# A change to a kernel

A Trainium2 kernel in raw Bass. Each change is traced through the code before it is run; then its result is given, and at the end why.

## The inputs

The reference program's inputs, by name, type and shape:

~~~text
x: float32 [1250, 768]
src: int32 [20000]
dst: int32 [20000]
L0_gnn_W1: float32 [1024, 768]
L0_gnn_att_src1: float32 [8, 128]
L0_gnn_att_dst1: float32 [8, 128]
L0_gnn_b1: float32 [1024]
L0_gnn_W2: float32 [768, 1024]
L0_gnn_att_src2: float32 [1, 768]
L0_gnn_att_dst2: float32 [1, 768]
L0_gnn_b2: float32 [768]
L0_mix_ln1_g: float32 [768]
L0_mix_ln1_b: float32 [768]
L0_mix_qkv_w: float32 [768, 2304]
L0_mix_qkv_b: float32 [2304]
L0_mix_w_orf: float32 [12, 64, 384]
L0_mix_proj_w: float32 [768, 768]
L0_mix_proj_b: float32 [768]
L0_mix_ln2_g: float32 [768]
L0_mix_ln2_b: float32 [768]
L0_mix_fc1_w: float32 [768, 3072]
L0_mix_fc1_b: float32 [3072]
L0_mix_fc2_w: float32 [3072, 768]
L0_mix_fc2_b: float32 [768]
L0_ffn_P: float32 [8, 768, 16]
L0_ffn_C: float32 [8, 64, 16]
L0_ffn_W1: float32 [8, 64, 16, 32]
L0_ffn_b1: float32 [8, 64, 32]
L0_ffn_W2: float32 [8, 64, 32, 16]
L0_ffn_b2: float32 [8, 64, 16]
L0_ffn_G1: float32 [128, 256]
L0_ffn_g1b: float32 [256]
L0_ffn_G2: float32 [256, 768]
L0_ffn_g2b: float32 [768]
L1_gnn_W1: float32 [768, 768]
L1_gnn_a_src1: float32 [8, 96]
L1_gnn_a_dst1: float32 [8, 96]
L1_gnn_b1: float32 [768]
L1_gnn_W2: float32 [768, 768]
L1_gnn_a_src2: float32 [1, 768]
L1_gnn_a_dst2: float32 [1, 768]
L1_gnn_b2: float32 [768]
L1_mix_W_qkv: float32 [768, 2304]
L1_mix_W_proj: float32 [768, 768]
L1_mix_b_proj: float32 [768]
L1_mix_gamma: float32 [768]
L1_mix_beta: float32 [768]
L1_mix_random_features: float32 [256, 64]
L1_ffn_w_in: float32 [512, 768]
L1_ffn_g_in: float32 [768]
L1_ffn_w_out: float32 [768, 256]
L1_ffn_g_out: float32 [256]
~~~

## The kernel

This version passes the check below. Parts that the changes do not touch are left out, as marked.

~~~python
from contextlib import ExitStack, contextmanager
import numpy as np
import concourse.bass as bass
from concourse import mybir
F32 = mybir.dt.float32
BF16 = mybir.dt.bfloat16
F32R = mybir.dt.float32r
F16 = mybir.dt.float16
I32 = mybir.dt.int32
I16 = mybir.dt.int16
ACT = mybir.ActivationFunctionType
ALU = mybir.AluOpType
# ... lines 13 to 15 left out
D = 768
NT = 10
TP = N // NT
KB = D // 128
HEADS = 12
HD = D // HEADS
HP = HEADS // 2
CHUNKS = [(0, 512), (512, 512), (1024, N - 1024)]
# ... lines 24 to 29 left out
ES, ER, EM, EH = 8, 16, 64, 32
EJ = EM * EH // 128
NPART = [(0, 0), (1, 0), (0, 1), (1, 1), (2, 0), (0, 2)]
LOGGED = (1, 3, 5, 7)
PLAIN = tuple(t for t in range(NT) if t not in LOGGED)
EXTRA = 128
RELEASED, RELEASED_AT = {}, []
def new_semaphore(nc, name):
    num = min(nc.free_semaphores, key=lambda n: (RELEASED.get(n, -1), n))
    return nc.alloc_semaphore(name, num=num)
class Stage:
    def __init__(self, nc, name):
        self.nc, self.name, self.sems = nc, name, []
# ... lines 43 to 45 left out
    def sb(self, name, shape, dt=F32):
        return self.ctx.enter_context(self.nc.sbuf_tensor(f"{self.name}_{name}", shape, dt))
    def ps(self, name, shape, dt=F32):
        return self.ctx.enter_context(self.nc.psum_tensor(f"{self.name}_{name}", shape, dt))
    def sem(self, name):
        s = new_semaphore(self.nc, f"{self.name}_{name}")
        self.sems.append(s)
        return s
# ... lines 54 to 60 left out
class Chain:
    def __init__(self, eng, sem, base=0):
        self.eng, self.sem, self.base, self.n = eng, sem, base, 0
    def done(self, ins):
        self.n += 1
        return ins.then_inc(self.sem, 1)
    def wait(self):
        self.eng.wait_ge(self.sem, self.base + self.n)
# ... lines 69 to 71 left out
def tokens(ap2d):
    return ap2d.rearrange("(t p) d -> p t d", p=TP)
def move_rows(eng, to, of, sem):
    eng.dma_start(to[0:ROWS], of[0:ROWS]).then_inc(sem, 16)
    eng.dma_start(to[ROWS:TP], of[ROWS:TP]).then_inc(sem, 16)
# ... lines 77 to 84 left out
    for _ in range(n):
        pe.matmul(bank[:, 0:256].rearrange("p (a n) -> p a n", a=2), ident[:], ident[:].unsqueeze(1).to_broadcast([128, 2, 128]),
                  start=True, stop=True)
class Edges:
    COLS, SLOTS = 8, 2
    def __init__(self, nc, sb, keys_d, adj_flat):
        self.nc, self.keys_d, self.adj_flat = nc, keys_d, adj_flat
        self.chunks = EC // self.COLS
        self.zero = sb("edge_zero", [TP, N // 2])
        self.key = sb("edge_key", [TP, EC])
        self.keys = sb("edge_keys", [TP, self.SLOTS, self.COLS * TP])
        self.weight = sb("edge_weight", [TP, TP], BF16)
        self.spare = sb("edge_spare", [TP, 1])
        self.off, self.val = sb("edge_off", [TP, EC], I32), sb("edge_val", [TP, EC])
        self.cleared = new_semaphore(nc, "edge_cleared")
        self.keys_ld = [new_semaphore(nc, f"edge_keys_ld{u}") for u in range(self.SLOTS)]
        self.cleared_n = 0
# ... lines 102 to 115 left out
    def __init__(self, nc, name, sb):
        self.room = sb(f"{name}_room", [128, NT * D])
        self.x = self.room[0:TP, :].rearrange("p (t d) -> p t d", t=NT)
        self.stored, self.stored_n = new_semaphore(nc, f"{name}_stored"), 32 * (NT // 2)
class EdgeCounts:
    def __init__(self, S, edges):
        self.edges, cols = edges, edges.COLS
        self.keys, self.keys_ld = edges.keys, edges.keys_ld
        self.total = S.sb("total", [TP, 2, cols])
        self.offset = S.sb("offset", [TP, 2, cols])
        self.summed, self.placed, self.ready = S.sem("edge_summed"), S.sem("edge_placed"), S.sem("edge_ready")
        self.added = [S.sem("added0"), S.sem("added1")]
        S.sems.append(edges.cleared)
        S.sems.extend(edges.keys_ld)
    def load(self, sp, k, u):
        sp.wait_ge(self.summed, (k - self.edges.SLOTS + 1) * self.edges.COLS)
        self.edges.load_keys(sp, k, u)
    def count(self, dve, k, u, nth):
        edges, cols = self.edges, self.edges.COLS
        own = bass.ds(k * cols, cols)
# ... lines 136 to 182 left out
        x_ld, gains_ld, low_ld, loaded = [S.sem(f"x_ld{g}") for g in range(pairs)], S.sem("gains_ld"), S.sem("low_ld"), S.sem("loaded")
# ... lines 184 to 333 left out
    def __init__(self, nc, name, sb, w_d):
        self.w, self.w_d = sb(f"{name}_w", [128, 2, KB, 128]), w_d
        self.loaded = new_semaphore(nc, f"{name}_first_ld")
    def load(self, sp):
        for k, c in enumerate((0, D)):
            sp.dma_start(self.w[:, k], kblocks(self.w_d)[:, :, c:c + 128]).then_inc(self.loaded, 16)
def performer_stage(nc, name, ident, y_parts, first, w_d, bias_cols, vbias_d, feat_d, per_head, m, scale, eps, out_d, edges=None, late=None, scan=None):
    mb_n = m // 128
    per = 512 // m
# ... lines 343 to 353 left out
    with Stage(nc, name) as S:
# ... lines 355 to 380 left out
        w_ld, w_high, w_split, o_st = S.sem("w_ld"), S.sem("w_high"), S.sem("w_split"), S.sem("o_st")
# ... lines 382 to 396 left out
        with nc.Block(no_gpsimd_drain=True) as block:
# ... lines 398 to 419 left out
                def store(g):
                    sp.wait_ge(o_kept, g * 4 + 5)
                    move_rows(sp, tokens(out_d)[:, :, bass.ds(g * 128, 128)], o[:], o_st)
# ... lines 423 to 465 left out
                def values(i, split):
                    g = i * 2
                    pe.wait_ge(w_split, split)
                    if not isinstance(i, int):
                        pe.wait_ge(exp_done, g * units + 1)
                    for t in range(NT):
                        if t >= 4 and t % 2 == 0:
                            pe.wait_ge(lo_done, g * 6 + 3 + t // 2 - 1)
                        for kb in range(KB):
                            for n, (yp, wp) in enumerate(passes):
                                ins = pe.matmul(wide[0:TP, phi_banks[t // 2], t % 2 * 256:t % 2 * 256 + 256],
                                                y_parts[yp][:, kb, t * TP:(t + 1) * TP], v_parts[wp][:, :, kb, :],
                                                start=(kb == 0 and n == 0), stop=(kb == KB - 1 and n == 2))
                        if t % 2 == 1:
                            ins.then_inc(v_proj, 1)
# ... lines 481 to 640 left out
            def _(dve):
# ... lines 642 to 658 left out
                def keep_values(i, first_bank=0, end=NT // 2):
                    for b in range(first_bank, end):
                        dve.wait_ge(v_proj, i * 5 + b + 1)
                        got = wide[0:TP, phi_banks[b], :].rearrange("p (t x c) -> p t x c", t=2, x=4)
                        to = v[:, 2 * b:2 * b + 2, :, 0:HD]
# ... lines 664 to 800 left out
class Shifts:
    def __init__(self, S, ident, heads, a_s, a_d, mx, a_s08, a_s02, shift_d, tps):
        self.ident, self.heads, self.shift_d, self.tps = ident, heads, shift_d, tps
        self.cols = a_s, a_d, mx, a_s08, a_s02
        self.m = S.sb("m", [TP, heads, NT])
        self.shift = S.sb("shift", [TP, 2, heads, NT])
        self.rows = S.sb("shift_rows", [heads * NT, 2, TP])
        self.chain, self.ready = S.sem("shift_chain"), S.sem("shift_ready")
        self.turned, self.kept, self.stored = S.sem("shift_turned"), S.sem("shift_kept"), S.sem("shift_stored")
    def make(self, dve):
        a_s, a_d, mx, a_s08, a_s02 = self.cols
        m, shift = self.m, self.shift
        steps_done = Chain(dve, self.chain)
        steps_done.done(dve.tensor_tensor(mx[:], mx[:], a_d[:], ALU.add))
        steps_done.done(dve.tensor_scalar(a_s02[:], a_s[:], 0.2, None, ALU.mult))
        steps_done.done(dve.tensor_scalar(a_s08[:], a_s[:], 0.8, None, ALU.mult))
        steps_done.wait()
        steps_done.done(dve.scalar_tensor_tensor(out=m[:], in0=mx[:], scalar=0.2, in1=mx[:], op0=ALU.mult, op1=ALU.max))
        steps_done.wait()
        dve.tensor_tensor(shift[:, 0], a_d[:], m[:], ALU.subtract).then_inc(self.ready, 1)
        dve.scalar_tensor_tensor(out=shift[:, 1], in0=a_d[:], scalar=0.2, in1=m[:],
                                 op0=ALU.mult, op1=ALU.subtract).then_inc(self.ready, 1)
# ... lines 823 to 827 left out
    def keep(self, dve):
        for r in range(2):
            dve.wait_ge(self.turned, r + 1)
            dve.tensor_copy(self.rows[:, r, :], self.tps(r)[0:self.heads * NT, 0:TP]).then_inc(self.kept, 1)
    def store(self, sp):
        sp.wait_ge(self.kept, 2)
        sp.dma_start(self.shift_d[:, 0:self.heads * N].rearrange("r (a n) -> a r n", n=TP), self.rows[:]).then_inc(self.stored, 16)
class FirstShift:
    def __init__(self, nc, name, sh, shift_d):
        self.sh, self.shift_d = sh, shift_d
        self.loaded = [new_semaphore(nc, f"{name}_first_sh_ld{u}") for u in range(2)]
    def load(self, sp):
# ... lines 840 to 849 stand in the diff
    first_of = {t0: p for p, (t0, _) in enumerate(pieces)}
    half = D // 2
    turns = [("a", 0)]
# ... lines 853 to 857 left out
    with Stage(nc, name) as S:
# ... lines 859 to 875 left out
        split, full_ready = S.sem("split"), S.sem("full_ready")
        xn_ld, x_ld = ([S.sem(f"{s}{p}") for p in range(len(pieces))] for s in ("xn_ld", "x_ld"))
        a_ld = [S.sem(f"a_ld{t}") for t in range(NT)]
        w_ld, bias_ld = [S.sem(f"w_ld{kb}") for kb in range(KB)], S.sem("bias_ld")
        centred = S.sem("centred")
        w_high, w_split, a_high, a_split = (S.sem(s) for s in ("w_high", "w_split", "a_high", "a_split"))
        rows_ld, chain = S.sem("rows_ld"), S.sem("chain")
# ... lines 883 to 889 stand in the diff
        shifts = Shifts(S, ident, *shift_of, lambda r: tps[:, r, KB * 128:KB * 128 + 128]) if shift_of is not None else None
        with nc.Block(no_gpsimd_drain=True) as block:
            @block.sync
            def _(sp):
                def load_tiles(to, src_d, sem, p):
                    tiles = slice(*pieces[p])
                    move_rows(sp, to[:, tiles, :], tokens(src_d)[:, tiles, :], sem[p])
                def load_a(t):
                    move_rows(sp, a[:, t, :], attn_d[t * TP:(t + 1) * TP, :], a_ld[t])
                def load_w(kb):
                    sp.dma_start(w[:, kb, :], w_d[kb * 128:(kb + 1) * 128, :]).then_inc(w_ld[kb], 16)
# ... lines 901 to 916 left out
                if shifts is not None:
                    shifts.store(sp)
                load_tiles(h, xn_d, xn_ld, 1)
                sp.wait_ge(w_split, KB)
                load_tiles(x, x_d, x_ld, 1)
                for t in range(5, NT):
                    load_a(t)
                load_tiles(h, xn_d, xn_ld, 2)
                load_tiles(x, x_d, x_ld, 2)
# ... lines 926 to 933 stand in the diff
                        move_rows(sp, tokens(sum_d)[:, t - 1:t + 1, :], late.tiles[:], late.stored)
# ... lines 935 to 942 stand in the diff
                    n = nth[kind, t]
                    if kind == "y":
                        pe.wait_ge(normed, t + 1)
# ... lines 946 to 959 left out
                for t in range(NT):
# ... lines 961 to 965 left out
                    for kb in range(KB):
                        if t == 0:
                            pe.wait_ge(w_split, kb + 1)
# ... lines 969 to 1029 left out
            def _(dve):
# ... lines 1031 to 1063 left out
                def total(t):
# ... lines 1065 to 1068 left out
                    else:
# ... lines 1070 to 1073 left out
                        to = late.tiles[:, t - NT + 2, :] if late is not None and t >= NT - 2 else x[:, t, :]
# ... lines 1075 to 1103 left out
def fc1_stage(nc, ident, yT, w_d, bias_cols, hidden, mask_d, rows_d, mx, next_cols, next_d, counts_d, logs_d):
# ... lines 1105 to 1109 left out
    with Stage(nc, "fc1") as S:
# ... lines 1111 to 1115 left out
        w_ld = [S.sem("w_ld0"), S.sem("w_ld1")]
        bias_ld, w_high, w_split, done, kept = (S.sem(s) for s in ("bias_ld", "w_high", "w_split", "done", "kept"))
        scan = MaxScan(S, mask_d, rows_d, 8, mx, room)
        next_st = S.sem("next_st")
        counts, log, absent = S.sb("counts", [TP, N], I16), S.sb("log", [TP, N]), S.sb("absent", [TP, N])
        counts_ld, at_least_one, absent_set, logged, log_ready, log_st = (S.sem(s) for s in (
            "counts_ld", "at_least_one", "absent_set", "logged", "log_ready", "log_st"))
        with nc.Block(no_gpsimd_drain=True) as block:
            @block.sync
            def _(sp):
                sp.dma_start(bias[:], bias_cols).then_inc(bias_ld, 16)
                def load(g, u):
                    sp.dma_start(w[:, u], kblocks(w_d)[:, :, bass.ds(g * 128, 128)]).then_inc(w_ld[u], 16)
# ... lines 1129 to 1230 left out
class LateSums:
    SLOTS = 4
    def __init__(self, nc, acc):
        self.acc = acc
        self.stored = [new_semaphore(nc, f"late_sums_st{u}") for u in range(self.SLOTS)]
    def wait(self, sp):
        for u in range(self.SLOTS):
            sp.wait_ge(self.stored[u], 32 * len(range(u, NT, self.SLOTS)))
def fc2_stage(nc, hidden, w_d, bias_d, more_bias_d, sum_d, ahead, ident, shift_of, first, late, expert_parts):
    groups = [(0, 4), (4, 3), (7, 3)]
    kb_n = 4 * KB
    steps = [(g, k) for g in range(len(groups)) for k in range(kb_n)]
    WR, HL, AS = 4, 3, LateSums.SLOTS
    wide, half = 4 * TP, D // 2
    with Stage(nc, "fc2") as S:
# ... lines 1246 to 1251 left out
        w_ld = [S.sem(f"w_ld{u}") for u in range(WR)]
        acc_ld = [S.sem(f"acc_ld{u}") for u in range(AS)]
        bias_ld, bias_ready, based, ahead_ld = (S.sem(s) for s in ("bias_ld", "bias_ready", "based", "ahead_ld"))
        w_high, w_split, x_high, x_split, step_done, o_done, summed = (S.sem(s) for s in (
# ... lines 1256 to 1263 left out
        def wait_step(eng, i):
            g, k = steps[i]
            if k == kb_n - 1:
                eng.wait_ge(o_done, sum(groups[g]))
            else:
                eng.wait_ge(step_done, g * (kb_n - 1) + k + 1)
        with nc.Block(no_gpsimd_drain=True) as block:
            @block.sync
            def _(sp):
                def load_acc(t):
                    if t >= AS:
                        sp.wait_ge(stored[t % AS], 32 * (t // AS))
                    move_rows(sp, acc[:, t % AS, :], sum_d[t * TP:(t + 1) * TP, :], acc_ld[t % AS])
                def store(t):
                    sp.wait_ge(summed, t + 1)
                    move_rows(sp, sum_d[t * TP:(t + 1) * TP, :], acc[:, t % AS, :], stored[t % AS])
                for i, (g, k) in enumerate(steps):
                    if i >= WR:
# ... lines 1282 to 1290 stand in the diff
                        move_rows(sp, more[:], row_bcast(more_bias_d, TP), bias_ld)
                    if i == kb_n + WR:
                        sp.wait_ge(x_split, kb_n)
                    if i >= kb_n + WR and i % 4 == 0 and i // 4 - KB - 1 < len(ahead):
                        move_rows(sp, *ahead[i // 4 - KB - 1], ahead_ld)
                    if i == 42:
                        shifts.store(sp)
# ... lines 1298 to 1300 left out
                    if k == 6 and g:
                        for t in range(sum(groups[g - 1]) - groups[g - 1][1], sum(groups[g - 1])):
                            store(t)
# ... lines 1304 to 1306 left out
                for t in range(groups[-1][0], NT):
                    store(t)
                sp.wait_ge(shifts.stored, 16)
                sp.wait_ge(ahead_ld, 32 * len(ahead))
# ... lines 1311 to 1317 stand in the diff
                for i, (g, k) in enumerate(steps):
                    t0, tn = groups[g]
                    u = i % HL
# ... lines 1321 to 1325 left out
                    pe.wait_ge(w_split, i + 1)
# ... lines 1327 to 1343 left out
            def _(act):
                for i, (g, k) in enumerate(steps):
# ... lines 1346 to 1349 left out
                    act.copy(x_hi[:, u, 0:tn * TP], rows_of(g, k)).then_inc(x_high, 1)
                    act.wait_ge(w_ld[i % WR], 16 * (i // WR + 1))
                    act.copy(w_hi[:, u, :], w[:, i % WR, :]).then_inc(w_high, 1)
# ... lines 1353 to 1389 left out
class Counts:
    SLOTS = 3
    def __init__(self, adj_d, mask_d, counts_d):
        self.adj_d, self.mask_d, self.counts_d = adj_d, mask_d, counts_d
def gat_project_stage(nc, name, ident, x_d, k, act_kind, bias_d, w_d, heads, width, asrc_d, adst_d, h, a_s, a_d, rows_d,
                      ahead=(), h_d=None, ternary=None, edges=None, first=None, ready=None):
    kb_n = k // 128
# ... lines 1397 to 1399 left out
    hh = max(heads // 2, 1)
    with Stage(nc, name) as S:
# ... lines 1402 to 1415 left out
        ahead_ld, h_st = S.sem("ahead_ld"), S.sem("h_st")
# ... lines 1417 to 1419 left out
        if ready is None:
            w_ld = [S.sem(f"w_ld{u}") for u in range(ws)]
        else:
            w_ld = ready[1].loaded
            S.sems.extend(w_ld)
        w_high, w_split, x_high = S.sem("w_high"), S.sem("w_split"), S.sem("x_high")
# ... lines 1426 to 1429 left out
        if edges is not None:
            slots = edges.SLOTS
            adj = S.sb("adj", [TP, slots, 2, N])
            mask = S.sb("mask", [TP, NT, N], BF16)
            counts = S.sb("counts", [TP, N], I16)
# ... lines 1435 to 1743 left out
class Ternary:
    def __init__(self, win_d, wout_d, rounded_d, wmean):
        self.weights = ((win_d, KB, 2 * wout_d.shape[0]), (wout_d, wout_d.shape[0] // 128, D))
        self.rounded_d, self.wmean = rounded_d, wmean
class BitRows:
    def __init__(self, sb, ternary, gin_d):
        self.weights, self.wmean, self.rounded_d = ternary.weights, ternary.wmean, ternary.rounded_d
        self.gin_d = gin_d
        self.quantised = [sb(f"w{k}q", [128, kb_n, cols], BF16) for k, (_, kb_n, cols) in enumerate(self.weights)]
        self.q = sb("q", [TP, NT, D], BF16)
        self.amax = sb("amax", [TP, NT])
class MaxScan:
    def __init__(self, S, mask, rows_d, heads, mx, room=None, slots=2, base=0):
        self.base = base
        self.rows_d, self.heads, self.mx, self.slots = rows_d, heads, mx, slots
        self.mask_d = None if len(mask.shape) == 3 else mask
        if room is not None:
            self.mask, self.row, self.sums = room
        else:
            self.mask = mask if self.mask_d is None else S.sb("mask", [TP, NT, N], BF16)
            self.row = S.sb("row", [TP, slots, N])
            self.sums = S.sb("sums", [TP, 2, N], BF16)
        self.top = S.sb("top", [TP, 2, NT])
        self.mask_ld, self.row_ld = S.sem("mask_ld"), [S.sem("row_ld0"), S.sem("row_ld1")]
        self.top_done, self.scanned, self.paced = S.sem("top_done"), S.sem("scanned"), S.sem("paced")
    def load(self, eng):
        for hd in range(self.heads):
            u = hd % self.slots
            if hd >= self.slots:
                eng.wait_ge(self.top_done, (hd - self.slots + 1) * NT)
            move_rows(eng, self.row[:, u, :], row_bcast(self.rows_d[hd * N:(hd + 1) * N], TP), self.row_ld[u])
            if hd == 0 and self.mask_d is not None:
                move_rows(eng, self.mask[:], tokens(self.mask_d), self.mask_ld)
# ... lines 1777 to 1781 left out
    def tiles(self, dve, hd, u, d0, d1):
        for d in range(d0, d1):
            dve.tensor_tensor_reduce(self.sums[:, d % 2, :], self.mask[:, d, :], self.row[:, u, :], 1.0, NEG,
# ... lines 1785 to 1787 left out
                dve.nop().then_inc(self.paced, 1)
    def finish(self, dve, hd, u):
        dve.tensor_copy(self.mx[:, bass.ds(hd, 1), :], self.top[:, u:u + 1, :]).then_inc(self.scanned, 1)
    def head(self, dve, hd, u, n):
# ... lines 1792 to 1798 stand in the diff
    PR, LEAD = NT // 2, 5
    np_, nl = len(PLAIN), len(LOGGED)
    order = [0, 2, 1, 4, 3, 6, 5, 8, 7, 9]
    pos = {s: k for k, s in enumerate(order)}
    with Stage(nc, name) as S:
        h = S.sb("h", [TP, NT, heads, w])
# ... lines 1805 to 1809 left out
        o = [S.sb("o", [TP, NT, per]), ahead.last]
        ops = S.ps("ops", [128, 2, 4, 512])
        sh_ld, o_st = first.loaded, [S.sem("o_st0"), S.sem("o_st1")]
        S.sems.extend(first.loaded)
        if late is not None:
# ... lines 1815 to 1820 stand in the diff
        def wait_weights(eng, hd, s):
            if s in LOGGED:
                eng.wait_ge(p_logged, hd * nl + nl + LOGGED.index(s) + 1)
            else:
                eng.wait_ge(p_done, hd * np_ + np_ + PLAIN.index(s) + 1)
        with nc.Block(no_gpsimd_drain=True) as block:
            @block.sync
            def _(sp):
                for u in range(2):
                    sp.nop().then_inc(o_st[u], 32)
                def load(hd, u):
                    for r in range(2):
# ... lines 1833 to 1855 stand in the diff
                    sp.wait_ge(late.stored, 32)
                for u in range(2):
                    sp.wait_ge(o_st[u], 32 * (heads // 2) + 32 - 32 * u)
            @block.gpsimd
            def _(pool):
                def mask(hd):
                    for n, s in enumerate(LOGGED):
                        pool.wait_ge(u_done, hd * NT + s + 1)
                        for r0, r1 in ((0, ROWS), (ROWS, TP)):
                            pool.dma_start(e[r0:r1, s, :], logs_d[n, r0:r1, :], accum_op=ALU.add).then_inc(masked[n], 16)
# ... lines 1866 to 1868 left out
            def _(act):
                def keep_out(hd, u, t):
                    b = t // 3
                    if t == 0:
                        act.wait_ge(rden_ready, hd + 1)
                        act.wait_ge(o_st[u], (hd - u) * 16 + 32)
                    act.activation(o[u][:, t, :], ops[0:TP, u, b, t % 3 * w:t % 3 * w + per], ACT.Copy,
                                   scale=rden[:, t:t + 1]).then_inc(o_kept, 1)
                def body(hd, last=None):
                    for k, s in enumerate(order):
                        if s in LOGGED:
                            act.wait_ge(masked[LOGGED.index(s)], hd * 32 + 32)
                            act.wait_ge(p_used, hd * NT + pos[s] + PR + 1)
                            act.activation(p[:, pos[s] % PR, :], e[:, s, :], ACT.Exp,
                                           bias=a_s02[:, bass.ds(hd, 1), s]).then_inc(p_logged, 1)
                        else:
                            act.wait_ge(u_done, hd * NT + s + 1)
                            act.activation(e[:, s, :], e[:, s, :], ACT.Exp,
                                           bias=a_s02[:, bass.ds(hd, 1), s]).then_inc(e_done, 1)
# ... lines 1888 to 1900 left out
            def _(dve):
# ... lines 1902 to 1924 left out
                def weights(hd, u, last=None, more=True):
                    for s in range(NT):
                        if s == 3 and last is not None:
                            scales(*last)
                        if isinstance(hd, int) and hd == 0:
                            for n in begin[s]:
                                ahead_of(hd, u, n, more)
                        else:
                            ahead_of(hd, u, s + LEAD, more)
# ... lines 1934 to 1939 stand in the diff
                with dve.Fori(0, heads // 2 - 1) as i:
                    for u in range(2):
                        weights(i * 2 + u + 1, 1 - u, (i * 2 + u, u))
                weights(heads - 1, 1, (heads - 2, 0), more=False)
                scales(heads - 1, 1)
            @block.tensor
            def _(pe):
# ... lines 1947 to 1961 left out
                pe.wait_ge(o_kept, heads * NT + NT)
                keep_warm(pe, ops[:, 0, 0, :], ident, 6)
class OneHeadIn:
    def __init__(self, nc, name, k, width, bias_d, w_d, asrc_d, adst_d):
        self.nc, self.name, self.kb_n, self.ctx, self.w_ctx = nc, name, k // 128, ExitStack(), ExitStack()
        self.last, self.stored_n = self.sb(self.ctx, "last", [TP, NT, width]), k - width
        self.bias, self.att = self.sb(self.ctx, "bias", [TP, k]), self.sb(self.ctx, "att", [TP, 2, D])
        self.w = self.sb(self.w_ctx, "w", [128, self.kb_n, D])
        self.from_d = bias_d, w_d, asrc_d, adst_d
        self.w_ld, self.rows_ld = new_semaphore(nc, f"{name}_w_ld"), new_semaphore(nc, f"{name}_rows_ld")
    def sb(self, ctx, s, shape, dt=F32):
        return ctx.enter_context(self.nc.sbuf_tensor(f"{self.name}_{s}", shape, dt, side="right"))
# ... lines 1974 to 1983 stand in the diff
class FirstCounts:
    def __init__(self, nc, name, tiles, counts_d):
        self.tiles, self.counts_d, self.loaded = tiles, counts_d, new_semaphore(nc, f"{name}_first_counts_ld")
    def load(self, sp):
        move_rows(sp, self.tiles[:], tokens(self.counts_d)[:, 0:2, :], self.loaded)
def one_head_project_stage(nc, name, ident, x_d, k, act_kind, own, mask_d, first, h_hi, h_lo, a_s08, a_s02, sh):
    kb_n = k // 128
# ... lines 1991 to 1993 left out
    with Stage(nc, name) as S:
        w, w_hi, w_lo = own.w, S.sb("w_hi", [128, kb_n, D], F32R), own.low_parts(S.ctx)
        bias, att = own.bias, own.att
        S.sems += [own.w_ld, own.rows_ld]
# ... lines 1998 to 2016 left out
        w_high, w_split, x_high = S.sem("w_high"), S.sem("w_split"), S.sem("x_high")
# ... lines 2018 to 2241 left out
def one_head_attend_stage(nc, name, ident, counts_d, first, h_hi, h_lo, a_s08, a_s02, sh, base_d, x, mv, eps=None, xT=None, bit=None, more=None):
# ... lines 2243 to 2249 left out
    with Stage(nc, name) as S:
        later = S.sb("counts", [TP, NT - 2, N], I16)
# ... lines 2252 to 2264 left out
            shift, ascale = S.sb("shift", [TP, NT]), S.sb("ascale", [TP, NT])
# ... lines 2266 to 2293 left out
        with nc.Block(no_gpsimd_drain=True) as block:
# ... lines 2295 to 2419 left out
            def _(dve):
# ... lines 2421 to 2483 left out
                for i in range(END if bit is not None else count + 2):
# ... lines 2485 to 2498 left out
                    if 0 <= i - 2 < count:
# ... lines 2500 to 2502 left out
                        dve.tensor_tensor(lo[:, j % PR, 0:wd], e[:, j % US, 0:wd], hi[:, j % PR, 0:wd].bitcast(F32),
                                          ALU.subtract).then_inc(lo_done, 1)
# ... lines 2505 to 2529 left out
class RouterIn:
    def __init__(self, nc, p_d):
        self.p_d, self.loaded = p_d, new_semaphore(nc, "router_p_ld")
    def place(self, sb):
        self.pw = sb("router_pw", [128, KB, 128])
    def load(self, sp):
        sp.dma_start(self.pw[:], kblocks(self.p_d)).then_inc(self.loaded, 16)
class ProjectWeights:
    def __init__(self, nc, name, sb, w_d):
        self.w, self.w_d = sb(f"{name}_w", [128, KB, w_d.shape[1]]), w_d
        self.loaded = [new_semaphore(nc, f"{name}_w_ld{kb}") for kb in range(KB)]
    def load(self, sp):
        for kb in range(KB):
            sp.dma_start(self.w[:, kb, :], self.w_d[kb * 128:(kb + 1) * 128, :]).then_inc(self.loaded[kb], 16)
class ExpertParts:
    def __init__(self, w1_d, parts_d):
        self.w1_d, self.parts_d = w1_d, parts_d
    def place(self, S):
        self.w1, self.pieces = S.sb("e_w1", [128, EM * EH]), S.sb("e_w1p", [128, 3, EM * EH], BF16)
# ... lines 2549 to 2568 stand in the diff
        self.z, self.w1 = sb("z", [128, 2, N], BF16), sb("w1", [128, 2, EM * EH], BF16)
        self.w2, self.b2 = sb("w2", [128, 2, EJ + 1, ER]), sb("b2", [EM, 2, 32])
        self.b1 = sb("b1", [128, ES, EJ])
        self.from_d = z_parts_d, w1_parts_d, b1_d, w2_d, b2_d
    def load_parts(self, sp, s, u, sem):
        z_parts_d, w1_parts_d, _, _, _ = self.from_d
        rows = slice(s * ER, (s + 1) * ER)
# ... lines 2576 to 2578 left out
    def load_bias(self, sp, sem):
        of = self.from_d[2].rearrange("s (m hh j) -> hh m s j", hh=2, j=EJ)
        for hh in range(2):
            sp.dma_start(self.b1[hh * EM:(hh + 1) * EM], of[hh]).then_inc(sem, 16)
    def load_second(self, sp, s, u, sem):
        w2_d, b2_d = self.from_d[3:]
        of = w2_d[s].rearrange("(mi hh jt) j r -> hh mi j jt r", mi=4, hh=2)
        for hh in range(2):
            for mi in range(4):
                sp.dma_start(self.w2[hh * EM + mi:(hh + 1) * EM:4, u, 0:EJ, :], of[hh, mi]).then_inc(sem, 16)
        sp.dma_start(self.b2[:, u, 0:ER], b2_d[s]).then_inc(sem, 16)
def router_stage(nc, ident, xT, ahead, c_d, z_parts_d, wT, doubled, g2_cols, g2_d, first):
    sm = ES * EM
    with Stage(nc, "router") as S:
        pw = ahead.pw
        S.sems.append(ahead.loaded)
        cb = S.sb("cb", [128, sm])
        zT, zr = S.sb("zT", [128, N]), S.sb("zr", [128, N])
        zp = S.sb("zp", [128, 3, N], BF16)
        raw, less, e = (S.sb(s, [TP, 2, ES, EM]) for s in ("raw", "less", "e"))
# ... lines 2599 to 2603 left out
        zps = S.ps("zps", [128, 3, 512])
        wps = S.ps("wps", [128, 2, 512])
        c_ld = S.sem("c_ld")
        z_done, z_kept, s_done, s_kept = (S.sem(s) for s in ("z_done", "z_kept", "s_done", "s_kept"))
# ... lines 2608 to 2614 stand in the diff
            return ((t + 1) * TP - 1) // 512
        with nc.Block(no_gpsimd_drain=True) as block:
            @block.sync
            def _(sp):
# ... lines 2619 to 2627 left out
                sp.wait_ge(z_split, 3)
                sp.dma_start(z_parts_d.rearrange("k p n -> p k n"), zp[:]).then_inc(parts_st, 16)
# ... lines 2630 to 2632 left out
                for t0, t1 in ((0, 4), (4, 8), (8, NT)):
                    cols = slice(t0 * TP, t1 * TP)
                    sp.wait_ge(w_kept, 2 * t1)
                    for two in range(2):
                        here, there = slice(two * EM, (two + 1) * EM), slice((1 - two) * EM, (2 - two) * EM)
                        sp.dma_start(wT[there, two:ES:2, cols], wT[here, two:ES:2, cols]).then_inc(doubled, 16)
                sp.wait_ge(g2_st, 16)
                sp.wait_ge(parts_ld, 16 * 2 * 2 * len(NPART))
# ... lines 2641 to 2654 stand in the diff
                    c0, cn = CHUNKS[c]
                    for kb in range(KB):
                        ins = pe.matmul(zps[:, c, 0:cn], pw[:, kb, :], xT[:, kb, c0:c0 + cn],
                                        start=(kb == 0), stop=(kb == KB - 1))
                    ins.then_inc(z_done, 1)
                def scores(t):
                    pe.wait_ge(z_kept, chunk_of(t) + 1)
                    if t >= 2:
                        pe.wait_ge(s_kept, t - 1)
                    pe.matmul(sps[0:TP, t % 2, :], zT[:, t * TP:(t + 1) * TP], cb[:], start=True, stop=True).then_inc(s_done, 1)
                pe.wait_ge(ahead.loaded, 16)
# ... lines 2666 to 2684 left out
            def _(act):
                def keep_scores(t):
# ... lines 2687 to 2690 left out
                    act.copy(raw[:, t % 2].rearrange("p s m -> p (s m)"), sps[0:TP, t % 2, :]).then_inc(s_kept, 1)
# ... lines 2692 to 2695 left out
                def keep_weights(t):
                    cols = slice(t * TP, (t + 1) * TP)
                    got = wps[:, t % 2, :].rearrange("p (b n) -> p b n", b=4)[:, :, 0:TP]
                    act.wait_ge(turned, t + 1)
                    for two in range(2):
                        here = slice(two * EM, (two + 1) * EM)
                        act.copy(wT[here, two:ES:2, cols], got[here]).then_inc(w_kept, 1)
                def keep_latent(c):
# ... lines 2704 to 2709 stand in the diff
                exps(0)
                keep_latent(1)
                keep_latent(2)
                for t in range(NT):
                    if t and t + 1 < NT:
                        keep_scores(t + 1)
                    if t:
# ... lines 2717 to 2722 stand in the diff
                dve.memset(cb[:], 0.0).then_inc(cb_zero, 1)
                dve.memset(first.b2[:, :, ER:32], 0.0).then_inc(cleared, 1)
                dve.memset(first.w2[:, :, EJ, :], 0.0).then_inc(cleared, 1)
                def best_of(t):
# ... lines 2727 to 2731 left out
                def take(t):
# ... lines 2733 to 2737 left out
                    dve.tensor_tensor(e[:, u], raw[:, u], best, ALU.subtract).then_inc(diff, 1)
# ... lines 2739 to 2772 left out
def expert_stage(nc, first, wT, doubled, combT, comb_stored, g2_d, x, mix_weights):
# ... lines 2774 to 2778 left out
    with Stage(nc, "expert") as S:
# ... lines 2780 to 2789 left out
        with nc.Block(no_gpsimd_drain=True) as block:
# ... lines 2791 to 2811 left out
            def _(pe):
# ... lines 2813 to 2822 left out
                def sums(q):
# ... lines 2824 to 2867 left out
class MixWeights:
    def __init__(self, nc, w1_d, b1_cols, w2_d):
        self.from_d = w1_d, b1_cols, w2_d
        self.loaded = new_semaphore(nc, "mix_w_ld")
    def place(self, sb):
        self.w1, self.b1, self.w2 = sb("mix_w1", [128, 2, 128]), sb("mix_b1", [128, 2]), sb("mix_w2", [128, 2, D])
    def load(self, sp):
        w1_d, b1_cols, w2_d = self.from_d
        sp.dma_start(self.b1[:], b1_cols).then_inc(self.loaded, 16)
        sp.dma_start(self.w1[:], w1_d.rearrange("p (g n) -> p g n", g=2)).then_inc(self.loaded, 16)
        sp.dma_start(self.w2[:], kblocks(w2_d)).then_inc(self.loaded, 16)
# ... lines 2879 to 2903 left out
        def piece(q):
            return tps[:, q % 2, 0:KB // 2 * 128].rearrange("p (kb n) -> p kb n", kb=KB // 2)[:, :, 0:TP]
# ... lines 2906 to 3026 left out
        loaded = S.sem("loaded")
# ... lines 3028 to 3210 left out
def gat_one_head(nc, name, ident, x_d, k, act_kind, own, counts_d, mask_d, base_d, x_of, mv_of,
                 eps=None, xT_of=None, bit_of=None, more=None):
    with ExitStack() as ctx:
        h_hi, h_lo = (ctx.enter_context(nc.sbuf_tensor(f"{name}_{s}", [TP, NT, D + 2], F32R)) for s in ("h_hi", "h_lo"))
        sh = ctx.enter_context(nc.sbuf_tensor(f"{name}_sh", [TP, 2, N], F32))
        a_s08, a_s02 = (ctx.enter_context(nc.sbuf_tensor(f"{name}_{s}", [TP, NT], F32)) for s in ("a_s08", "a_s02"))
        first = FirstCounts(nc, name, ctx.enter_context(nc.sbuf_tensor(f"{name}_counts01", [TP, 2, N], I16)), counts_d)
# ... lines 3218 to 3226 left out
def gps_two_layers(nc, inp, out_d):
# ... lines 3228 to 3231 left out
    xn_d, attn_d, sum_d, x2_d = (dram(s, [N, D]) for s in ("xn_d", "attn_d", "sum_d", "x2_d"))
    counts_d = dram("counts_d", [N, N], I16)
    h0_d, h1_d = dram("h0_d", [N, 8 * 129]), dram("h1_d", [N, 8 * 97])
# ... lines 3235 to 3238 left out
    logs_d = dram("logs_d", [len(LOGGED), TP, N])
    g1a_d, g1b_d = dram("g1a_d", [N, 7 * 128]), dram("g1b_d", [N, 7 * 96])
    rows_d, shift_d = dram("rows_d", [8 * N]), dram("shift_d", [2, 8 * N])
# ... lines 3242 to 3245 left out
    def sb(ctx, name, shape, dt=F32, side="left"):
        return ctx.enter_context(nc.sbuf_tensor(name, shape, dt, side=side))
    def high_low(ctx, name, side="left"):
        return sb(ctx, f"{name}_hi", [128, KB, N], F32R, side), sb(ctx, f"{name}_lo", [128, KB, N], F32R, side)
    with ExitStack() as top:
        ident = sb(top, "ident", [128, 128])
# ... lines 3252 to 3254 left out
        with ExitStack() as ctx:
            edges = Edges(nc, lambda s, shape, dt=F32: sb(ctx, s, shape, dt), keys_d, adj_flat)
            late = LateRows(nc, "xn", lambda s, shape: sb(ctx, s, shape))
# ... lines 3258 to 3267 left out
        with ExitStack() as graph:
            with ExitStack() as mlp:
# ... lines 3270 to 3277 left out
                first_shift = FirstShift(nc, "gat00att", rows[:, 0:4 * N].rearrange("p (u r n) -> p u r n", u=2, r=2), shift_d)
                counts = rows[:, 4 * N:4 * N + NT * N // 2].bitcast(I16).rearrange("p (t n) -> p t n", t=NT)
                a_s08, a_s02 = (rows[:, c0:c0 + 8 * NT].rearrange("p (h t) -> p h t", h=8) for c0 in (9 * N, 9 * N + 8 * NT))
                sums = LateSums(nc, sb(mlp, "late_sums", [TP, LateSums.SLOTS, D], side="right"))
# ... lines 3282 to 3285 left out
            own = OneHeadIn(nc, "gat01proj", 1024, 128, inp["L0_gnn_b1"], inp["L0_gnn_W2"],
                            inp["L0_gnn_att_src2"], inp["L0_gnn_att_dst2"])
            gat_attend_stage(nc, "gat00att", ident, counts, 8, 128, a_s08, a_s02, shift_d, g1a_d, h0_d, own, logs_d, first_shift, sums=sums)
        with ExitStack() as layer:
            between = layer.enter_context(ExitStack())
            with ExitStack() as ffn:
# ... lines 3292 to 3298 left out
                with ExitStack() as ctx:
# ... lines 3300 to 3306 left out
                    doubled = new_semaphore(nc, "router_doubled")
                    router_stage(nc, ident, xT, router_in, inp["L0_ffn_C"], z_parts_d, wT, doubled, inp["L0_ffn_g2b"], g2_d, first)
                    combT, comb_stored = xT[:, 0, :], new_semaphore(nc, "comb_stored")
# ... lines 3310 to 3313 left out
                mix_stage(nc, ident, combT, comb_stored, mix_weights, x1, 1e-5, x2_d, xn_d, parts, project_weights)
            gat_project_stage(nc, "gat10proj", ident, xn_d, D, None, None, inp["L1_gnn_W1"], 8, 96,
                              inp["L1_gnn_a_src1"], inp["L1_gnn_a_dst1"], None, a_s, a_d, rows_d, h_d=h1_d, ternary=ternary, first=first,
                              ready=(parts, project_weights))
            between.close()
            performer_stage(nc, "perf1", ident, parts, first, inp["L1_mix_W_qkv"], None, None, inp["L1_mix_random_features"], False, 256,
                            1.0, 1e-6, attn_d, scan=(mask_d, rows_d, 8, mx))
# ... lines 3321 to 3334 stand in the diff
                                      lambda: sb(ctx, "mv3", [TP, NT, 2], side="right"),
                                      bit_of=lambda: BitRows(lambda s, shape, dt=F32: sb(ctx, f"bitrows_{s}", shape, dt, side="right"),
                                                             ternary, inp["L1_ffn_g_in"]))
            bitlinear_stage(nc, ident, x3, bit, inp["L1_ffn_g_out"], out_d)
# ... lines 3339 to 3381 left out
~~~

## The check

Each version is built for the chip and then run in the instruction-level simulator with its race detector on. The run must end, and the outputs must be finite and agree with the reference within bounds. A version can fail by a data race, a semaphore race, a deadlock, NaN or inf, wrong values, a read of memory that it has not written, or a refusal by the build. The simulator fills memory that was never written with NaN and refuses most reads of bytes that still belong to an earlier tile. The race detector takes semaphore waits and drains, with what follows from them, as order. Queue order serves between TensorE's matmuls and transposes, except in the row-tile case below; on another engine it does not order a compute instruction's write after an earlier compute instruction's read, whatever the distance. It also counts as data races, when nothing orders them, two engines on one PSUM bank and 32-partition quadrant, reads included; two matmuls from different row tiles of one tiling mode into one bank and quadrant; and two Pool instructions in which different Q7 cores both read or both write the same 16 partitions, the cores being counted from each operand's start partition. A wait on an engine's compute instruction covers its earlier compute instructions. Most reads of SBUF or PSUM bytes last written under another tensor's name are refused, padding included.

## Change 1, to the kernel above

~~~diff
--- before.py
+++ after.py
@@ -840,10 +840,17 @@
         for u in range(2):
             for r in range(2):
                 move_rows(sp, self.sh[:, u, r, :], row_bcast(self.shift_d[r, u * N:(u + 1) * N], TP), self.loaded[u])
+class PlainCounts:
+    def __init__(self, nc, name, tiles, counts_d):
+        self.tiles, self.counts_d = tiles, counts_d
+        self.loaded = {s: new_semaphore(nc, f"{name}_counts_ld{s}") for s in PLAIN}
+    def load(self, sp):
+        for s in PLAIN:
+            move_rows(sp, self.tiles[:, s, :], tokens(self.counts_d)[:, s, :], self.loaded[s])
 class LateStore:
     def __init__(self, nc, name, tiles):
         self.tiles, self.stored = tiles, new_semaphore(nc, f"{name}_late_st")
-def proj_stage(nc, name, ident, attn_d, w_d, bias_d, xn_d, x_d, sum_d, eps, gain, shift, yT, ahead=(), more_shift_d=None,
+def proj_stage(nc, name, ident, attn_d, w_d, bias_d, xn_d, x_d, sum_d, eps, gain, shift, yT, counts=None, more_shift_d=None,
                shift_of=None, first=None, late=None):
     turn = yT is not None
     pieces = [(0, 2), (2, 5), (5, NT)]
@@ -883,7 +890,6 @@
         turned, kept, y_kept, h_done, h_read, var_ready, std_ready = (S.sem(s) for s in (
             "turned", "kept", "y_kept", "h_done", "h_read", "var_ready", "std_ready"))
         normed, sum_ready, stored = S.sem("normed"), S.sem("sum_ready"), S.sem("stored")
-        ahead_ld = S.sem("ahead_ld")
         def turned_a(t):
             n = nth["a", t]
             return tps[:, n % 2, 0:KB * 128].rearrange("p (kb n) -> p kb n", kb=KB)[:, :, 0:TP]
@@ -926,8 +932,8 @@
                 if first is not None:
                     sp.wait_ge(shifts.stored, 16)
                     first.load(sp)
-                for to, src_d in ahead:
-                    move_rows(sp, to, src_d, ahead_ld)
+                if counts is not None:
+                    counts.load(sp)
                 for t in range(1, NT, 2):
                     sp.wait_ge(sum_ready, t + 1)
                     if late is not None and t == NT - 1:
@@ -935,8 +941,6 @@
                     else:
                         move_rows(sp, tokens(sum_d)[:, t - 1:t + 1, :], x[:, t - 1:t + 1, :], stored)
                 sp.wait_ge(stored, 32 * NT // 2 - (32 if late is not None else 0))
-                if ahead:
-                    sp.wait_ge(ahead_ld, 32 * len(ahead))
             @block.tensor
             def _(pe):
                 def turn_tile(kind, t):
@@ -1282,9 +1286,9 @@
                         sp.wait_ge(w_split, i - WR + 1)
                     sp.dma_start(w[:, i % WR, :], w_d[k * 128:(k + 1) * 128, :]).then_inc(w_ld[i % WR], 16)
                     t0, tn = groups[g]
-                    if i == 20:
+                    if i == 4:
                         expert_parts.load(sp)
-                    if i == 50:
+                    if i == 56:
                         expert_parts.store(sp)
                     if i == 10:
                         move_rows(sp, bias[:], row_bcast(bias_d, TP), bias_ld)
@@ -1311,7 +1315,7 @@
                 sp.wait_ge(expert_parts.stored, 16)
             @block.gpsimd
             def _(pool):
-                expert_parts.make(pool)
+                expert_parts.make(pool, lambda eng, n: eng.wait_ge(w_split, 6 + 2 * n))
             @block.tensor
             def _(pe):
                 keep_warm(pe, ops[:, 3, :], ident, 9)
@@ -1792,7 +1796,7 @@
         self.start(dve, hd, u, n)
         self.tiles(dve, hd, u, 0, NT)
         self.finish(dve, hd, u)
-def gat_attend_stage(nc, name, ident, adj, heads, width, a_s08, a_s02, shift_d, out_d, h_d, ahead, logs_d, first, late=None, sums=None):
+def gat_attend_stage(nc, name, ident, adj, heads, width, a_s08, a_s02, shift_d, out_d, h_d, ahead, logs_d, first, late=None, sums=None, counts=None):
     per = width
     w = per + 1
     banks = [(0, 3), (3, 3), (6, 3), (9, 1)]
@@ -1815,6 +1819,8 @@
             S.sems.append(late.stored)
         if sums is not None:
             S.sems.extend(sums.stored)
+        if counts is not None:
+            S.sems.extend(counts.loaded.values())
         u_done, e_done, p_done, p_used = (S.sem(s) for s in ("u_done", "e_done", "p_done", "p_used"))
         chain, rden_ready, o_kept = (S.sem(s) for s in ("chain", "rden_ready", "o_kept"))
         p_logged, masked = S.sem("p_logged"), [S.sem(f"masked{n}") for n in range(nl)]
@@ -1833,23 +1839,22 @@
                         move_rows(sp, sh[:, u, r, :], row_bcast(shift_d[r, bass.ds(hd * N, N)], TP), sh_ld[u])
                 def store(hd, u):
                     sp.wait_ge(o_kept, hd * NT + 3 * NT)
-                    move_rows(sp, tokens(out_d)[:, :, bass.ds(hd * per, per)], o[u][:], o_st[u])
+                    move_rows(sp, tokens(out_d)[:, :, hd * per:(hd + 1) * per], o[u][:], o_st[u])
                 for t in range(NT):
                     move_rows(sp, h[:, t].rearrange("p h w -> p (h w)"), h_d[t * TP:(t + 1) * TP, :], h_ld[t])
                 if sums is not None:
                     sums.wait(sp)
-                ahead.load(sp)
-                def next_rows(hd, u):
+                def next_rows(hd):
                     sp.wait_ge(u_done, (hd - 1) * NT)
-                    load(hd, u)
-                next_rows(2, 0)
-                next_rows(3, 1)
+                    load(hd, hd % 2)
+                next_rows(2)
+                next_rows(3)
                 store(0, 0)
-                with sp.Fori(1, heads // 2 - 1) as i:
-                    next_rows(i * 2 + 2, 0)
-                    store(i * 2 - 1, 1)
-                    next_rows(i * 2 + 3, 1)
-                    store(i * 2, 0)
+                for hd in range(4, heads):
+                    next_rows(hd)
+                    ahead.load_weights(sp, (2 * hd - 8, 2 * hd - 7))
+                    store(hd - 3, (hd - 3) % 2)
+                ahead.load_rows(sp)
                 store(heads - 3, 1)
                 store(heads - 2, 0)
                 if late is not None:
@@ -1934,6 +1939,8 @@
                         if s not in LOGGED:
                             dve.wait_ge(e_done, hd * np_ + PLAIN.index(s) + 1)
                             dve.wait_ge(p_used, hd * NT + pos[s] + PR + 1)
+                            if counts is not None and isinstance(hd, int) and hd == 0:
+                                dve.wait_ge(counts.loaded[s], 32)
                             dve.scalar_tensor_tensor(out=p[:, pos[s] % PR, :], in0=e[:, s, :], scalar=1.0, in1=adj[:, s, :],
                                                      op0=ALU.min, op1=ALU.mult).then_inc(p_done, 1)
                 weights(0, 0)
@@ -1974,10 +1981,12 @@
     def low_parts(self, ctx):
         self.w_ctx.close()
         return self.sb(ctx, "w_lo", [128, self.kb_n, D], F32R)
-    def load(self, sp):
-        bias_d, w_d, asrc_d, adst_d = self.from_d
-        for kb in range(self.kb_n):
-            sp.dma_start(self.w[:, kb, :], w_d[kb * 128:(kb + 1) * 128, :]).then_inc(self.w_ld, 16)
+    def load_weights(self, sp, blocks):
+        for kb in blocks:
+            if kb < self.kb_n:
+                sp.dma_start(self.w[:, kb, :], self.from_d[1][kb * 128:(kb + 1) * 128, :]).then_inc(self.w_ld, 16)
+    def load_rows(self, sp):
+        bias_d, _, asrc_d, adst_d = self.from_d
         move_rows(sp, self.bias[:], row_bcast(bias_d, TP), self.rows_ld)
         move_rows(sp, self.att[:, 0, :], row_bcast(asrc_d, TP), self.rows_ld)
         move_rows(sp, self.att[:, 1, :], row_bcast(adst_d, TP), self.rows_ld)
@@ -2549,20 +2558,28 @@
         self.w1_ld, self.split, self.less, self.stored = (S.sem(s) for s in ("e_w1_ld", "e_w1_split", "e_w1_less", "e_w1_st"))
     def load(self, sp):
         sp.dma_start(self.w1[:], self.w1_d.rearrange("s r n -> (s r) n")).then_inc(self.w1_ld, 16)
-    def make(self, pool):
+    PIECES = 4
+    def make(self, pool, pace):
         tiles = self.w1[:].rearrange("p (m hh j) -> p j hh m", hh=2, j=EJ)
-        def piece(k):
-            return self.pieces[:, k, :].rearrange("p (j hh m) -> p j hh m", hh=2, j=EJ)
+        step, done = EJ // self.PIECES, 0
         pool.wait_ge(self.w1_ld, 16)
         for k in range(3):
-            if k:
-                pool.wait_ge(self.less, k)
-            pool.tensor_copy(piece(k), tiles).then_inc(self.split, 1)
-            if k < 2:
-                pool.wait_ge(self.split, k + 1)
-                pool.tensor_tensor(tiles, tiles, piece(k), ALU.subtract).then_inc(self.less, 1)
+            to = self.pieces[:, k, :].rearrange("p (j hh m) -> p j hh m", hh=2, j=EJ)
+            for n in range(self.PIECES):
+                js = slice(n * step, (n + 1) * step)
+                pace(pool, done)
+                done += 1
+                if k:
+                    pool.wait_ge(self.less, (k - 1) * self.PIECES + n + 1)
+                pool.tensor_copy(to[:, js], tiles[:, js]).then_inc(self.split, 1)
+            for n in range(self.PIECES if k < 2 else 0):
+                js = slice(n * step, (n + 1) * step)
+                pace(pool, done)
+                done += 1
+                pool.wait_ge(self.split, k * self.PIECES + n + 1)
+                pool.tensor_tensor(tiles[:, js], tiles[:, js], to[:, js], ALU.subtract).then_inc(self.less, 1)
     def store(self, sp):
-        sp.wait_ge(self.split, 3)
+        sp.wait_ge(self.split, 3 * self.PIECES)
         sp.dma_start(self.parts_d.rearrange("k p n -> p k n"), self.pieces[:]).then_inc(self.stored, 16)
 class ExpertIn:
     def __init__(self, sb, z_parts_d, w1_parts_d, b1_d, w2_d, b2_d):
@@ -2608,7 +2625,7 @@
         best_ready, taken, diff, exp_done, chosen, summed, scaled, weighed = (S.sem(s) for s in (
             "best_ready", "taken", "diff", "exp_done", "chosen", "summed", "scaled", "weighed"))
         turned, w_kept = S.sem("turned"), S.sem("w_kept")
-        z_split, pchain = S.sem("z_split"), S.sem("pchain")
+        z_split, z_less = S.sem("z_split"), S.sem("z_less")
         parts_st, g2_st, parts_ld, w_ld = (S.sem(s) for s in ("parts_st", "g2_st", "parts_ld", "w_ld"))
         cb_zero, cleared = S.sem("cb_zero"), S.sem("cleared")
         def chunk_of(t):
@@ -2641,14 +2658,10 @@
                 sp.wait_ge(w_ld, 16 * (2 + 2 * 9))
             @block.gpsimd
             def _(pool):
-                steps_done = Chain(pool, pchain)
                 pool.wait_ge(z_kept, 3)
-                for k in range(3):
-                    nc.gpsimd.tensor_copy(zp[:, k, :], zT[:] if k == 0 else zr[:]).then_inc(z_split, 1)
+                for k in range(2):
                     pool.wait_ge(z_split, k + 1)
-                    if k < 2:
-                        steps_done.done(nc.gpsimd.tensor_tensor(zr[:], zT[:] if k == 0 else zr[:], zp[:, k, :], ALU.subtract))
-                        steps_done.wait()
+                    nc.gpsimd.tensor_tensor(zr[:], zT[:] if k == 0 else zr[:], zp[:, k, :], ALU.subtract).then_inc(z_less, 1)
             @block.tensor
             def _(pe):
                 def latent(c):
@@ -2704,6 +2717,10 @@
                     c0, cn = CHUNKS[c]
                     act.wait_ge(z_done, c + 1)
                     act.copy(zT[:, c0:c0 + cn], zps[:, c, 0:cn]).then_inc(z_kept, 1)
+                def split_latent(k):
+                    if k:
+                        act.wait_ge(z_less, k)
+                    act.copy(zp[:, k, :], zT[:] if k == 0 else zr[:]).then_inc(z_split, 1)
                 keep_latent(0)
                 keep_scores(0)
                 keep_scores(1)
@@ -2717,6 +2734,8 @@
                         exps(t)
                     if t:
                         keep_weights(t - 1)
+                    if t in (1, 3, 5):
+                        split_latent(t // 2)
                 keep_weights(NT - 1)
             @block.vector
             def _(dve):
@@ -3321,14 +3340,15 @@
         with ExitStack() as graph:
             counts = sb(graph, "counts1", [TP, NT, N], I16)
             a_s08, a_s02 = (sb(graph, f"{s}_1", [TP, 8, NT]) for s in ("a_s08", "a_s02"))
+            plain_counts = PlainCounts(nc, "gat10att", counts, counts_d)
             late = LateStore(nc, "proj1", sb(graph, "late1", [TP, 2, D]))
             first_shift = FirstShift(nc, "gat10att", sb(graph, "sh1", [TP, 2, 2, N]), shift_d)
             proj_stage(nc, "proj1", ident, attn_d, inp["L1_mix_W_proj"], inp["L1_mix_b_proj"], xn_d, x2_d, sum_d,
-                       1e-5, inp["L1_mix_gamma"], inp["L1_mix_beta"], None, ahead=[(counts[:], tokens(counts_d))], more_shift_d=inp["L1_gnn_b2"],
+                       1e-5, inp["L1_mix_gamma"], inp["L1_mix_beta"], None, counts=plain_counts, more_shift_d=inp["L1_gnn_b2"],
                        shift_of=(8, a_s, a_d, mx, a_s08, a_s02, shift_d), first=first_shift, late=late)
             own = OneHeadIn(nc, "gat11proj", D, 96, inp["L1_gnn_b1"], inp["L1_gnn_W2"],
                             inp["L1_gnn_a_src2"], inp["L1_gnn_a_dst2"])
-            gat_attend_stage(nc, "gat10att", ident, counts, 8, 96, a_s08, a_s02, shift_d, g1b_d, h1_d, own, logs_d, first_shift, late)
+            gat_attend_stage(nc, "gat10att", ident, counts, 8, 96, a_s08, a_s02, shift_d, g1b_d, h1_d, own, logs_d, first_shift, late, counts=plain_counts)
         with ExitStack() as ctx:
             x3, _, bit = gat_one_head(nc, "gat11", ident, g1b_d, D, "elu", own, counts_d, mask_d, sum_d,
                                       lambda: sb(ctx, "x3", [TP, NT, D], side="right"),
~~~

### Trace

1. Hunks in order.
   - `PlainCounts`: six semaphores, one per tile of `PLAIN` = 0, 2, 4, 6, 8, 9.
   - `proj_stage`: `ahead` and `ahead_ld` give way to `counts.load(sp)`, with the closing wait gone.
   - fc2: `expert_parts.load` moves from step 20 to 4, `store` from 50 to 56; `make` takes a pace on `w_split`.
   - `gat_attend_stage`: a `counts` argument, its semaphores in `S.sems`, the SP loop unrolled, W2 blocks loaded inside it, and a DVE wait on `counts.loaded[s]`.
   - `OneHeadIn.load` is split into `load_weights` and `load_rows`.
   - `ExpertParts.make` works in four pieces.
   - `router_stage`: the `zp` copies go from Pool to ACT; `z_less` replaces `pchain`.
   - The layer 1 calls are adapted.

2. Counts tiles. `move_rows(sp, self.tiles[:, s, :], tokens(self.counts_d)[:, s, :], self.loaded[s])` is two DMAs, so 32 per semaphore. Both sides are [TP, N] int16. The printed reader is `in1=adj[:, s, :]` under `if s not in LOGGED`, so tiles 1, 3, 5 and 7 are unwritten but that reader never names them. Logged weights come from ACT's Exp of `e`. In `weights(0, 0)` hd is the int 0, so DVE waits 32 on each of the six before its first read. Later heads run on the same DVE after those waits. No other tile's DMAs share a semaphore, so 32 means landed.

3. Is a count semaphore cleared while its DMA is in flight? The six are not in proj's `S.sems`; they enter attend's list, where DVE has awaited all six at 32. Layer 0 passes no counts, so `is not None` guards both uses there. The removed `ahead_ld` wait protected a buffer that lives in `graph`, outside proj, and its replacement is the DVE wait. Closed.

4. fc2 pacing. EJ = 64·32/128 = 16, `step` = 4. Pieces number 4+4+4+4+4 = 20, `done` 0 to 19, so the pace asks `w_split` for 6, 8, ..., 44. Steps number 3·24 = 72. Step 43's weights are issued by SP before step 56, and SP at 56 has already waited `w_split >= 53`. Could SP waiting for 12 at 56 block Pool? Pool's last need is 44, already met; the w1 load was issued at step 4, and nothing printed makes the weight split wait on Pool. No cycle.

5. fc2 pieces, by numbers. At k=0 copies raise `split` 1..4; subtract n waits `split >= n+1`, raising `less` 1..4. At k=1 copy n waits `less >= n+1`, raising `split` 5..8; subtract n waits 5+n, raising `less` 5..8. At k=2 copy n waits 5+n, giving `split` 9..12. `store` waits 12. Each in-place subtract follows the read of its own piece, and each copy follows its subtract. Different pieces take different j at stride 1 within hh stride 16 and m stride 32, so their fp32 elements are disjoint. All operands start at partition 0, so each Q7 core keeps its own 16 partitions. The Trainium skill's warning that consecutive Pool instructions are no barrier is met by these waits.

6. Attend SP order. Old loop, i = 1, 2: rows 4, store 1, rows 5, store 2, rows 6, store 3, rows 7, store 4. New, hd = 4..7: rows hd, blocks, `store(hd - 3, (hd - 3) % 2)`: the same. Stores 5 and 6 follow. `o_st[0]` gets 32+4·32 = 160 and `o_st[1]` 32+3·32 = 128, equal to the final waits. The column slice `hd * per:(hd + 1) * per` has the same width.

7. W2 blocks. hd 4..7 gives (0,1), (2,3), (4,5), (6,7). Layer 0 has kb_n = 8, all loaded. Layer 1 has 6; 6 and 7 are skipped by `kb < self.kb_n`. Total 16·kb_n on `w_ld`, and 96 on `rows_ld`, as before. The loads still follow `sums.wait(sp)`, so late sums sharing right-side space are stored first. The consumers' waits are left out, but totals and issue order are unchanged.

8. Router handshake. ACT k=0 raises `z_split` 1; Pool waits 1, writes `zr`, `z_less` 1; ACT waits 1, copies, `z_split` 2; Pool waits 2, rewrites `zr`, `z_less` 2; ACT copies, `z_split` 3. Pool's rewrite follows ACT's read, and its own earlier write is ordered through ACT. SP waits 3 before storing `zp`. `t in (1, 3, 5)` gives k = 0, 1, 2. Pool waits `z_kept` 3, raised before ACT's loop. No cycle. ACT may write bf16 in SBUF, and Pool touches no PSUM.

9. Suspicion: does ACT's `split_latent(0)` read `zT` too early? It reads all of `zT`, which ACT wrote in `keep_latent(0..2)`, and there is no `z_kept` wait on ACT. Between `keep_latent(2)` and this read ACT issues `keep_scores(2)`, `exps(1)` and two copies of `keep_weights(0)`. The only printed wait there is `act.wait_ge(turned, t + 1)`. `scores(2)` asks only for z_kept 1, because 3·TP − 1 is below 512. An order exists if `turned` 1 follows a DVE or PE wait on `s_kept` 3, since `keep_scores(2)` is issued after `keep_latent(2)`. The DVE loop and the PE loop that decide it are left out.

10. Weight of step 9. The Trainium skill measures stale same-engine reads only for consecutive instructions and says one intervening DVE op removes them. Its ScalarE case concerns an accumulator output used as the next op's scale. Four or more ACT instructions stand between here. The check names write-after-read as unordered at any distance; this is a read after a write. It stays the one open point, without a printed line proving a race.

11. SBUF: no new tile anywhere, so no sum is needed. Semaphores: six added, `ahead_ld` dropped, `pchain` replaced one for one.

12. Weighing. Counts, pieces, unrolled loop and handshake all balance in numbers. The riskiest access is `act.copy(zp[:, 0, :], zT[:])`, whose printed support is the distance on the ACT queue and the `turned` wait just before it; if that order is not accepted, the failure would be a data race. The forecast is a pass with that reservation.

Verdict before the run: it passes the check (chance of passing: 64 in 100).

### Result

The version failed with a data race.

~~~text
RaceCondition: Single-core race (core 0)
READ(router_zT) without proper synchronization with prior op WRITE(router_zT) which is Activation instruction #1193, but this READ is only synchronized with Activation instructions through #1192.
Prior Instruction I-15145 : ACT TensorCopy wait:S[router_z_done]>=2 out=[dt.float32@router_zT_set+512:[[1250, 128], [1, 512]]] in=[dt.float32@router_zps_set+512:[[1536, 128], [1, 512]]]  update:S[router_z_kept]++1
Current Instruction I-15158 : ACT TensorCopy out=[dt.bfloat16@router_zp_set:[[3750, 128], [1, 1250]]] in=[dt.float32@router_zT_set:[[1250, 128], [1, 1250]]]  update:S[router_z_split]++1
~~~

## Trying a fix

Step 9 found this access. The message's READ is `split_latent(0)`'s copy of `zT`; its WRITE, #1193 raising `z_kept`, is `keep_latent(1)`, since it starts at column 512. ACT's waits cover only #1192. A repair can make ACT wait for `z_kept` 3 there.

~~~diff
--- before.py
+++ after.py
@@ -2721,4 +2721,6 @@
                     if k:
                         act.wait_ge(z_less, k)
+                    else:
+                        act.wait_ge(z_kept, 3)
                     act.copy(zp[:, k, :], zT[:] if k == 0 else zr[:]).then_inc(z_split, 1)
                 keep_latent(0)
~~~

`z_kept` reaches 3 only after all three `keep_latent` copies, which ACT issues before its loop, so the wait orders the whole read of `zT` and cannot deadlock. The copies for k 1 and 2 already wait on `z_less`. No semaphore or tile is added. The remaining risk is a second fault that this one hid, in the paced pieces, the counts semaphores or the attend loop; their printed counts balance. Chance of passing: 80 in 100.

The patched version passed the check.

The pass confirms that the missing `z_kept` wait was the only fault the check had left to report; the patched version was not run on a chip. The patch cures it: the whole read of `zT` now follows the completion of all three `keep_latent` copies. It keeps the split on ACT and gives up only ACT's freedom to start that copy before its own writes finish. The other hunks passed together and were not tested alone.

## Why change 1 failed

The deciding rule is the check's: semaphore waits and drains, with what follows from them, make order, and between compute instructions queue order serves only TensorE's matmuls and transposes, except in the row-tile case. Before the change Pool made this copy after `pool.wait_ge(z_kept, 3)`. The change moved the copy to ACT and left that wait on Pool.

Harm on a chip is unclear. The stale reads that the Trainium skill measured were between consecutive instructions; here several ACT instructions intervene.

The trace in hindsight. Step 9 found the right pair and noted that ACT has no `z_kept` wait, then left the order to hang on whether `turned` 1 implies `s_kept` 3. No printed line supports that: `keep_weights(0)` waits for `turned` 1, while `keep_scores(2)` and `exps(1)` concern later tiles.

Step 10 went wrong by weighing distance: "Four or more ACT instructions stand between here". It also set the read after a write apart because the check's text names a write after a read. The check takes waits and drains as order and, between compute instructions, grants queue order only to TensorE. It also let a DVE measurement, one intervening op, speak for ScalarE. Step 12 then forecast a pass with "the distance on the ACT queue" as support.

Comparing the removed Pool copy, which stood behind `pool.wait_ge(z_kept, 3)`, with its bare replacement would have shown the lost wait. The counts in steps 5, 6 and 8 hold.

To carry over. When a copy moves to the engine that produced its input, check that the wait in front of the old copy moves with it. Distance on the ACT queue is no order for this check.
